# A change to a kernel

A Trainium2 kernel in raw Bass. Each change is traced through the code before it is run; then its result is given, and at the end why.

## The inputs

From the reference program:

~~~python
kernel_name = 'mk_adaln_ffn_d2_seqx_r4_0f5260'
~~~

The reference program's inputs, by name, type and shape:

~~~text
x: float32 [32, 64, 512]
cond_2048: float32 [32, 512]
L0_cond_coupling: float32 [512, 512]
L0_cond_bias: float32 [512]
L0_ffn_w1: float32 [2048, 512]
L0_ffn_w2: float32 [512, 2048]
L1_cond_W_emb: float32 [512, 1024]
L1_cond_b_emb: float32 [1024]
L1_cond_g_norm: float32 [512]
L1_cond_W_qkv: float32 [512, 1536]
L1_cond_g_q: float32 [32]
L1_cond_g_k: float32 [32]
L1_cond_W_out: float32 [512, 512]
L1_ffn_weight: bfloat16 [512, 512]
L1_ffn_bias: bfloat16 [512]
~~~

## The kernel

This version passes the check below. Parts that the changes do not touch are left out, as marked.

~~~python
import concourse.bass as bass
from concourse import mybir
from contextlib import ExitStack
def linear_terms(h, eps, beta, rates):
    def add(*terms):
        out = {}
        for k, d in terms:
            for name, v in d.items():
                out[name] = out.get(name, 0.0) + k * v
        return out
    q = [{"q": 1.0}] + [{f"z{s}": rates[s - 2]} for s in (2, 3, 4)]
    p = [{"p": 1.0}]
    for s in range(3):
        step = rates[s] * eps
        p.append(add((1.0, p[0]), (step, q[s]), (-step * beta, p[s])))
    p_next = add((-1 / 3, p[0]), (1 / 3, p[1]), (2 / 3, p[2]), (1 / 3, p[3]),
                 (rates[3] * eps, q[3]), (-rates[3] * eps * beta, p[3]))
    rest1 = add((-1.0, p[0]))
    rest2 = add((1 / rates[1], q[0]), (-1.0, p[1]))
    rest3 = add((1 / rates[2], q[0]), (-1.0, p[2]))
    rest4 = add((-1 / 3, q[0]), (1 / 3, q[1]), (2 / 3, q[2]), (-rates[3], p[3]))
    return rest1, rest2, rest3, rest4, p_next
def reservoir_ffn_attention_kernel(nc, x, cond, cond_T, coupling_T, bias, w1_T, w2_T, W_emb, b_emb, g_norm,
                                   W_qkv, g_q, g_k, W_out, wf_T, bf, out):
    f32, bf16, f8 = mybir.dt.float32, mybir.dt.bfloat16, mybir.dt.float8e4
    ALU, ACT, AX = mybir.AluOpType, mybir.ActivationFunctionType, mybir.AxisListType.X
    B, T, N = x.shape
    F = w1_T.shape[1]
    P = 128
    J = P // B
    NJ = N // J
    KC = N // P
    FC = F // P
    TS = P // B
    G = T // TS
    STAGES = 4
    SLOTS = TS * STAGES
    D = g_q.shape[0]
    HEADS = N // D
    HR = P // D
    PAIRS = B // 2
    BLOCKS = PAIRS // 4
    H, EPSILON, ALPHA, BETA, CLAMP = 0.01, 0.08, 0.7, 0.8, 20.0
    SHIFT = ALPHA / BETA
    RATE = [H / 2, H / 2, H, H / 6]
    LIN1, LIN2, LIN3, LIN4, PNEXT = linear_terms(H, EPSILON, BETA, RATE)
    LIFT = [1 + 1 / RATE[0], 1.0, 1.0, 1 + 1 / (3 * RATE[3])]
    IN_SCALE = [1.0, RATE[0], RATE[1], RATE[2]]
    ROUND = 12582912.0
    CONSTS = 7
    PIECES, PIECE = 8, KC * F // 8
    SUMS = 4
    x1_dram = nc.dram_tensor("x1_dram", [B, T, N], f32, kind="Internal").ap()
    v_dram = nc.dram_tensor("v_dram", [B, T, N], f32, kind="Internal").ap()
    ctx = ExitStack()
    with ctx:
        def sb(name, shape, dt=f32):
            return ctx.enter_context(nc.sbuf_tensor(name, shape, dt))
        def sem(name):
            return ctx.enter_context(nc.semaphore(name))
        W_c = sb("W_c", [P, KC, N])
        big = sb("big", [P, 16384])
        QT = big[:, 0:8192].rearrange("p (c b t) -> p c b t", c=KC, b=B)
        KT = big[:, 8192:16384].rearrange("p (c b t) -> p c b t", c=KC, b=B)
# ... lines 65 to 71 left out
        W_emb_raw = W_x[:, :, :].rearrange("p c n -> p (c n)")[:, 0:KC * 2 * N].rearrange("p (c n) -> p c n", c=KC)
        W_o = W_c
        wf_raw = sb("wf_raw", [P, KC, N], bf16)
        wf_q = sb("wf_q", [P, KC, N], f8)
        bf_all = sb("bf_all", [P, N], bf16)
        ident, ident_b = sb("ident", [P, P]), sb("ident_b", [P, P], bf16)
        ones = sb("ones", [P, P])
        round_c, unround_c = sb("round_c", [P, 1]), sb("unround_c", [P, 1])
# ... lines 80 to 84 left out
        def carve(words):
            taken[0] += words
            return arena[:, taken[0] - words:taken[0]]
# ... lines 88 to 129 left out
        PT = at_rest[:, 0:1024].rearrange("p (g t) -> p g t", t=P)
# ... lines 131 to 137 left out
        VD = D + 1
        v_ones = sb("v_ones", [P, 2, 2 * 2 * HR, VD])
        row_max, row_recip = sb("row_max", [P, HEADS]), sb("row_recip", [P, 2, HEADS // 2])
        PS = ctx.enter_context(nc.psum_tensor("PS", [P, 8, 512], f32))
        ic = PS[:, 0, 0:NJ]
        HALF = NJ // 2
# ... lines 144 to 148 left out
        names = """ld_coupling ld_state ld_p ld_bias ld_w1 ld_w2 ld_emb ld_cond ld_bemb ld_gnorm ld_wqkv ld_gains
# ... lines 150 to 158 left out
            qk_squared qk_sumsq qk_var qk_rms qk_normed qkT_ps qkT_done v_ready
            qk_loaded0 qk_loaded1 v_loaded0 v_loaded1 ones_ready v_ones_ready logits_ready max_ready shifted exp_ready PT_ps PT_ready o_ps recip_ready
            o_ready oT_ps oT_done wout_ps y_done ymax_step ymax_ps y_factor yq_ready_dve yq_ready_act f_ps f_bf f_bias f_done
            x1_loaded stored passed""".split()
        S = {n: sem(n) for n in names}
        def at(n, level, per, c):
            return n * per + (c - level * per)
        def wait(eng, name, value):
            if isinstance(value, int) and value <= 0:
                return
            eng.wait_ge(S[name], value)
        def hold(eng, *pairs):
            for name, value in pairs:
                wait(eng, name, value)
            eng.sem_inc(S["passed"], 1)
        block = ctx.enter_context(nc.Block())
        def run_groups(eng, group):
            for n in range(3):
                group(n, n)
            with eng.Fori(3, G - 1) as i:
                group(i, 3)
            for n in range(G - 1, G + 3):
                group(n, n)
        def run_pairs(eng, block_of_pairs):
            block_of_pairs(0, 0)
            with eng.Fori(1, BLOCKS - 1) as i:
                block_of_pairs(i, 1)
            block_of_pairs(BLOCKS - 1, BLOCKS - 1)
        def parts(kind):
            return kind < G, kind == G - 1, 1 <= kind <= G, 2 <= kind <= G + 1, 3 <= kind <= G + 2
        def step_of(n, t):
            return n * TS + t
        def slot_of(n, s):
            return n * SLOTS + s
        def halves_of(n, s):
            return n * (2 * SLOTS) + 2 * s
        def half(h):
            return slice(HALF * h, HALF * h + HALF)
        def load_qk(sp, a, m):
            for w, src in enumerate((QT, KT)):
                sp.dma_start(qk_pair[m][:, w, :, :].rearrange("p c (b t) -> p c b t", b=2),
                             src[:, :, bass.ds(a * 2, 2), :]).then_inc(S[f"qk_loaded{m}"], 16)
        def load_v(sp, a, m):
            for e in range(2):
                for b in range(2):
                    sp.dma_start(v_pair[m][T * e:T * e + T, b, :, :],
                                 v_dram[bass.ds(a * 2 + b, 1), :, :].rearrange(
                                     "o t (c e f) -> (o t) c e f", e=2, f=P)[:, :, e, :]
                                 ).then_inc(S[f"v_loaded{m}"], 16)
# ... lines 208 to 210 left out
        def _(sp):
# ... lines 212 to 216 left out
            def load_drive(n):
                if not (isinstance(n, int) and n == 0):
                    hold(sp, ("drive_ready", step_of(n, 0)))
                for j in range(J):
                    sp.dma_start(drive_raw[B * j:B * j + B, :, :],
                                 x[:, bass.ds(n * TS, TS), NJ * j:NJ * j + NJ]).then_inc(S["drive_loaded"], 16)
# ... lines 223 to 230 left out
            sp.dma_start(wf_raw[:, :, :], wf_T.rearrange("(c p) n -> p c n", p=P)).then_inc(S["ld_wf"], 16)
            for r in range(HR):
                sp.dma_start(gain_q[D * r:D * r + D, :], g_q.unsqueeze(1)).then_inc(S["ld_gains"], 16)
                sp.dma_start(gain_k[D * r:D * r + D, :], g_k.unsqueeze(1)).then_inc(S["ld_gains"], 16)
# ... lines 235 to 242 left out
            def group(n, kind):
                rec, last, up, down, att = parts(kind)
                if rec and not last and kind > 0:
                    load_drive(n + 1)
                if kind == G:
                    wait(sp, "ic_ready", G * SLOTS)
                    sp.dma_start(W_o[:, :, :], W_out.rearrange("(c p) n -> p c n", p=P)).then_inc(S["ld_wout"], 16)
                if down:
                    hold(sp, ("x1_ready", at(n, 2, 1, 0)))
                    for t in range(TS):
                        sp.dma_start(x_tok[B * t:B * t + B, :],
                                     x[:, bass.ds(n * TS + (t - 2 * TS), 1), :].rearrange("b t d -> (b t) d")
                                     ).then_inc(S["x_loaded"], 16)
                def gather(t):
                    hold(sp, ("q_clipped", step_of(n, t + 1)))
                    for j in range(J):
                        sp.dma_start(q_tok[B * t:B * t + B, NJ * j:NJ * j + NJ],
                                     q_ring[B * j:B * j + B, t, :]).then_inc(S["q_gathered"], 16)
                if rec:
                    hold(sp, ("q_rounded", at(n, 1, 1, 1)), ("q_absmax", at(n, 1, 1, 1)))
                    gather(0)
                if down:
                    hold(sp, ("x1_ready", at(n, 2, 1, 1)))
                    for t in range(TS):
                        sp.dma_start(x1_dram[:, bass.ds(n * TS + (t - 2 * TS), 1), :].rearrange("b t d -> (b t) d"),
# ... lines 268 to 274 left out
                if att:
                    hold(sp, ("v_ready", at(n, 3, 1, 1)))
                    for t in range(TS):
                        sp.dma_start(v_dram[:, bass.ds(n * TS + (t - 3 * TS), 1), :].rearrange("b t d -> (b t) d"),
# ... lines 279 to 287 left out
            with sp.Fori(0, PAIRS // 2 - 1) as i:
                for m in range(2):
                    hold(sp, ("logits_ready", i * 2 + (m + 1)))
                    load_qk(sp, i * 2 + (m + 2), m)
                    hold(sp, ("v_ones_ready", i * 2 + (m + 1)))
                    load_v(sp, i * 2 + (m + 2), m)
            sp.wait_ge(S["x1_stored"], 16 * TS * G)
            for m in range(2):
                sp.wait_ge(S[f"qk_loaded{m}"], 32 * (PAIRS // 2))
            for part in range(2):
                tiles = slice(part * PAIRS // 2, (part + 1) * PAIRS // 2)
                sp.dma_start(x1_all[:, tiles, :], x1_rows[tiles, :, :].rearrange("a p n -> p a n")
                             ).then_inc(S["x1_loaded"], 16)
            with sp.Fori(0, PAIRS // 2) as i:
                hold(sp, ("f_done", i * 2 + 2))
                sp.dma_start(out_rows[bass.ds(i * 2, 2), :, :].rearrange("a p n -> p a n"),
                             x1_all[:, bass.ds(i * 2, 2), :]).then_inc(S["stored"], 16)
            sp.wait_ge(S["stored"], 16 * (PAIRS // 2))
        @block.gpsimd
        def _(pool):
            nc.gpsimd.memset(ident[:, :], 0.0).then_inc(S["consts_zero"], 1)
            nc.gpsimd.memset(ident_b[:, :], 0.0).then_inc(S["consts_zero"], 1)
            nc.gpsimd.memset(ones[:, :], 1.0).then_inc(S["consts_ready"], 1)
# ... lines 311 to 315 left out
            pool.wait_ge(S["consts_zero"], 2)
            for m in (ident, ident_b):
                nc.gpsimd.affine_select(out=m[:, :], in_=m[:, :], compare_op=ALU.not_equal, fill=1.0, base=0,
                                        pattern=[[-1, P]], channel_multiplier=1).then_inc(S["consts_ready"], 1)
# ... lines 320 to 323 left out
            def add_bias(t):
                nc.gpsimd.tensor_tensor(drive[:, t, :], drive_raw[:, t, :], bias_N[:, :], ALU.add
                                        ).then_inc(S["drive_ready"], 1)
# ... lines 327 to 329 left out
            def scales(name, k, sumsq, mx, width, mean, base):
                nc.gpsimd.tensor_scalar(k[0], sumsq, 1e-24, 1.0 / width, ALU.max, ALU.mult).then_inc(S[name], 1)
                wait(pool, name, base + 1)
                nc.gpsimd.tensor_tensor(k[1], k[0], minus_half[:, 0:1], ALU.pow).then_inc(S[name], 1)
                hold(pool, (name, base + 2))
                nc.gpsimd.tensor_scalar(k[2], mx, k[1], 1e-5, ALU.mult, ALU.max).then_inc(S[name], 1)
                wait(pool, name, base + 3)
                nc.gpsimd.tensor_tensor(k[3], k[2], minus_one[:, :], ALU.pow).then_inc(S[name], 1)
                nc.gpsimd.tensor_scalar(k[5], k[2], 1.0 / 127, mean, ALU.mult, ALU.mult).then_inc(S[name], 1)
                hold(pool, (name, base + 4))
                nc.gpsimd.tensor_scalar(k[4], k[3], 127.0, k[1], ALU.mult, ALU.mult).then_inc(S[name], 1)
            OPS = 15
            def group(n, kind):
                rec, last, up, down, att = parts(kind)
                for s in range(SLOTS):
                    t, stage = divmod(s, STAGES)
                    q = q_ring[:, (t - 1) % TS, :]
                    done = n * (OPS * TS) + t * OPS
                    def op(ins):
                        ins.then_inc(S["pool_rec"], 1)
                    def times(dst, src, k):
                        op(nc.gpsimd.tensor_scalar(dst[:, :], src, float(k), 0.0, ALU.mult, ALU.add))
                    def plus(dst, a, b):
                        return nc.gpsimd.tensor_tensor(dst[:, :], a[:, :], b[:, :], ALU.add)
                    def factor_x1():
                        hold(pool, ("x1_sumsq", at(n, 2, 1, 1)))
                        nc.gpsimd.tensor_scalar(var_x, ss_x, 1.0 / N, 1e-6, ALU.mult, ALU.add).then_inc(S["x1_var"], 1)
                        wait(pool, "x1_var", at(n, 2, 1, 1))
                        wait(pool, "x2_scaled", at(n, 2, 1, 0))
                        nc.gpsimd.tensor_tensor(rms_x, var_x, minus_half[:, 0:1], ALU.pow).then_inc(S["x1_rms"], 1)
                    if rec and stage == 0:
                        if kind == 0 and s == 0:
                            pool.wait_ge(S["ld_state"], 16 * J)
                        hold(pool, ("q_clipped", step_of(n, t)), ("p_ready", step_of(n, t + 1)), ("drive_ready", step_of(n, t + 1)),
                             ("p_a_ready", step_of(n, t)))
                        times(pl[0], p_st[:, :], LIN3["p"])
# ... lines 366 to 372 left out
                        if down and s == 8:
                            factor_x1()
                        hold(pool, ("lin3a_ready", step_of(n, t + 1)))
                        times(pl[1], q, LIN4["q"])
                        wait(pool, "pool_rec", done + 5)
                        op(plus(pl[2], pl[3], pl[0]))
                        wait(pool, "pool_rec", done + 7)
                        op(plus(pl[3], pl[2], pl[1]))
                    if down and not rec and s == 8:
                        factor_x1()
                    if rec and stage == 1:
                        hold(pool, ("state_ready", halves_of(n, s)))
                        times(pl[0], z[2][:, :], LIN4["z2"])
                        times(pl[4], p_st[:, :], PNEXT["p"])
# ... lines 387 to 391 left out
                        op(plus(pl[4], pl[4], pl[1]))
                        hold(pool, ("lin4a_ready", step_of(n, t + 1)), ("pool_rec", done + 13))
                        op(plus(pl[2], pl[4], pl[2]))
                    if rec and stage == 2:
                        hold(pool, ("state_ready", halves_of(n, s)))
                        times(pl[3], z[3][:, :], PNEXT["z3"])
                        wait(pool, "pool_rec", done + 15)
                        plus(p_a, pl[2], pl[3]).then_inc(S["p_a_ready"], 1)
                    if up and s == 3:
                        hold(pool, ("q_sumsq", at(n, 1, 1, 1)), ("q_absmax", at(n, 1, 1, 1)),
                             ("gelu_done", at(n, 1, 4, 0)), ("q_rounded", at(n, 1, 1, 0)))
                        scales("q_scale", k_q, ss_q, mx_q, N, wmean[:, 0:1], at(n, 1, 6, 0))
                    if up and s == 14:
                        hold(pool, ("h_total", at(n, 1, 2, 2)), ("h_rounded", at(n, 1, 4, 0)), ("x1_ready", at(n, 1, 1, 0)))
                        scales("h_scale", k_h, sst_h, mxt_h, F, wmean[:, 1:2], at(n, 1, 6, 0))
                    if rec and not last and stage == 2:
                        hold(pool, ("drive_loaded", n * (16 * J) + 32 * J), ("v2_ready", step_of(n, t + 1)),
                             ("pool_rec", done + 4))
                        add_bias(t)
                    if att and s in (7, 11):
                        w = 0 if s == 7 else 1
                        hs = slice(HEADS * w, HEADS * w + HEADS)
                        hold(pool, ("qk_sumsq", at(n, 3, 2, w + 1)))
                        nc.gpsimd.tensor_scalar(var_qk[:, hs], ss_qk[:, hs], 1.0 / D, 1e-6, ALU.mult,
                                                ALU.add).then_inc(S["qk_var"], 1)
# ... lines 417 to 422 left out
            def with_ones(m):
                nc.gpsimd.tensor_copy(v_ones[:, m, :, 0:D], v_pair[m].rearrange("p b c (r d) -> p (b c r) d", d=D)
                                      ).then_inc(S["v_ones_ready"], 1)
            for m in range(2):
                pool.wait_ge(S[f"v_loaded{m}"], 64)
                with_ones(m)
            with pool.Fori(1, PAIRS // 2) as i:
                for m in range(2):
                    hold(pool, ("o_ps", i * 2 + (m - 1)), (f"v_loaded{m}", i * 64 + 64))
                    with_ones(m)
        @block.scalar
        def _(act):
# ... lines 435 to 438 left out
            def magnitudes(k, i):
                wait(act, ("ld_w1", "ld_w2")[k], 16)
                part = slice(i * (KC * F // SUMS), (i + 1) * (KC * F // SUMS))
                nc.scalar.activation(w_view[:, 8192:16384][:, part], (w1_raw, w2_raw)[k][:, part], ACT.Abs,
                                     accum_out=wsum[:, SUMS * k + i:SUMS * k + i + 1]).then_inc(S["wabs"], 1)
            def signs(k, i):
                wait(act, "w_rounded", PIECES * k + i + 1)
                part = slice(i * PIECE, (i + 1) * PIECE)
                nc.scalar.activation((w_view[:, 0:8192], w_view[:, 8192:16384])[k][:, part],
                                     (w1_raw, w2_raw)[k][:, part], ACT.Sign, bias=unround_c[:, :]
                                     ).then_inc(S["w_ready"], 1)
            def prepare(s):
# ... lines 451 to 462 left out
            def group(n, kind):
                rec, last, up, down, att = parts(kind)
                def round_h(level, c):
                    wait(act, "h_scale", at(n, level, 6, 6))
                    hc = h[:, N * c:N * c + N]
                    nc.scalar.activation(hc, hc, ACT.Identity, scale=k_h[4], bias=round_c[:, :]
                                         ).then_inc(S["h_rounded"], 1)
                def gelu(c):
                    wait(act, "up_ready", at(n, 1, 4, c + 1))
                    wait(act, "h_quant", at(n, 1, 2, 0))
                    if kind == 1:
                        act.wait_ge(S["emb_ps"], 1)
                    nc.scalar.activation(h[:, N * c:N * c + N], ps_up[c % 2], ACT.Gelu, scale=k_q[5]
                                         ).then_inc(S["gelu_done"], 1)
                def square_h(c):
                    wait(act, "gelu_done", at(n, 1, 4, c + 1))
                    wait(act, "h_sumsq", at(n, 1, 4, c))
                    wait(act, "h_total", at(n, 1, 2, 0))
                    nc.scalar.activation(junk_h[:, :], h[:, N * c:N * c + N], ACT.Square, accum_out=ss_h[:, c:c + 1]
                                         ).then_inc(S["h_sumsq"], 1)
                for s in range(SLOTS):
# ... lines 484 to 551 left out
                    if up and s == 15:
                        round_h(1, 0)
                    if rec and not (last and s == SLOTS - 1):
                        for i in range(2):
                            wait(act, "qT_ready", halves_of(n, s + 1) + i + 1)
# ... lines 557 to 560 left out
            def keep_oT(a):
                wait(act, "oT_ps", a + 1)
                nc.scalar.activation(oT[:, :, bass.ds(a * P, P)],
                                     ps_T4.rearrange("p (c t) -> p c t", c=KC), ACT.Copy).then_inc(S["oT_done"], 1)
            def pairs(i, kind):
                for k in range(4):
                    a, m = i * 4 + k, k % 2
                    wait(act, "shifted", a + 1)
                    nc.scalar.activation(expo[m], expo[m], ACT.Exp).then_inc(S["exp_ready"], 1)
                    wait(act, "PT_ps", a + 1)
                    wait(act, "o_ps", a)
                    nc.scalar.activation(PT[:, 0:4, :], ps_T4.rearrange("p (g t) -> p g t", g=4), ACT.Copy
                                         ).then_inc(S["PT_ready"], 1)
                    if not (kind == 0 and k == 0):
                        keep_oT(i * 4 + (k - 1))
            run_pairs(act, pairs)
            keep_oT(PAIRS - 1)
            act.wait_ge(S["y_factor"], 4)
            for part in range(2):
                tokens = slice(part * (B * T // 2), (part + 1) * (B * T // 2))
                for c in (2, 3):
                    nc.scalar.activation(y_q8[:, c, tokens], yT[:, c, tokens], ACT.Copy, scale=y_scale, saturate=False
                                         ).then_inc(S["yq_ready_act"], 1)
            def outputs(i):
                for m in range(4):
                    wait(act, "f_ps", i * 4 + (m + 1))
                    wait(act, "f_done", i * 4 + (m - 1))
                    nc.scalar.activation(y_b[m % 2], PS[:, m, :], ACT.Copy, scale=out_scale).then_inc(S["f_bf"], 1)
# ... lines 589 to 592 left out
        def _(dve):
# ... lines 594 to 600 left out
            def drives(t):
                nc.vector.scalar_tensor_tensor(out=v1[:, :], in0=p_st[:, :], scalar=LIN1["p"], in1=drive[:, t, :],
                                               op0=ALU.mult, op1=ALU.add).then_inc(S["v1_ready"], 1)
                nc.vector.scalar_tensor_tensor(out=v2[:, :], in0=p_st[:, :], scalar=LIN2["p"], in1=drive[:, t, :],
                                               op0=ALU.mult, op1=ALU.add).then_inc(S["v2_ready"], 1)
            drives(0)
            def weight_factor(k):
                wait(dve, "wsum_ps", k + 1)
                nc.vector.tensor_reduce(wtotal[:, k:k + 1], PS[:, (1, 4)[k], 0:SUMS], AX, ALU.add
                                        ).then_inc(S["w_factor"], 1)
                wait(dve, "w_factor", 3 * k + 1)
                nc.vector.tensor_scalar(wmean[:, k:k + 1], wtotal[:, k:k + 1], 1.0 / (N * F), 1e-5, ALU.mult, ALU.max
                                        ).then_inc(S["w_factor"], 1)
                wait(dve, "w_factor", 3 * k + 2)
                nc.vector.reciprocal(wscale[:, k:k + 1], wmean[:, k:k + 1]).then_inc(S["w_factor"], 1)
            def round_weight(k, i):
                wait(dve, "w_factor", 3 * k + 3)
                wait(dve, "wabs", SUMS * (k + 1))
                w = (w1_raw, w2_raw)[k][:, i * PIECE:(i + 1) * PIECE]
                nc.vector.tensor_scalar(w, w, wscale[:, k:k + 1], ROUND, ALU.mult, ALU.add
                                        ).then_inc(S["w_rounded"], 1)
            def prepare(s):
                if 5 <= s < 5 + KC:
                    if s == 5:
                        dve.wait_ge(S["ld_wf"], 16)
                    nc.vector.tensor_reduce(wf_maxes[:, s - 5:s - 4], wf_raw[:, s - 5, :], AX, ALU.max,
                                            apply_absolute_value=True).then_inc(S["wf_step"], 1)
                if s == 9:
                    weight_factor(0)
# ... lines 630 to 664 left out
                if s == 21:
                    dve.wait_ge(S["ld_gains"], 32 * HR)
                    nc.vector.tensor_scalar(gain_q[:, :], gain_q[:, :], float(D) ** -0.5, None, ALU.mult).then_inc(S["gains_ready"], 1)
            def group(n, kind):
                rec, last, up, down, att = parts(kind)
                def clip_q(to, count):
                    nc.vector.tensor_scalar(q_ring[:, to, :], q_raw[:, :], CLAMP, -CLAMP, ALU.min, ALU.max
                                            ).then_inc(S["q_clipped"], 1)
                    wait(dve, "q_clipped", count)
                def recurrence(s):
                    t, stage = divmod(s, STAGES)
                    step = step_of(n, t)
                    if stage == 0 and not (kind == 0 and t == 0):
                        if t == 1:
                            wait(dve, "q_gathered", n * 256)
# ... lines 680 to 684 left out
                    if stage == 0:
                        wait(dve, "v2_ready", step + 1)
                        nc.vector.scalar_tensor_tensor(out=lin2[:, :], in0=cur, scalar=LIN2["q"], in1=v2[:, :],
                                                       op0=ALU.mult, op1=ALU.add).then_inc(S["lin2_ready"], 1)
                    elif stage == 1:
                        wait(dve, "lin3a_ready", step + 1)
                        nc.vector.scalar_tensor_tensor(out=lin3[:, :], in0=cur, scalar=LIN3["z2"], in1=lin3a[:, :],
                                                       op0=ALU.mult, op1=ALU.add).then_inc(S["lin3_ready"], 1)
                    elif stage == 2:
                        wait(dve, "lin4a_ready", step + 1)
                        nc.vector.scalar_tensor_tensor(out=lin4[:, :], in0=cur, scalar=LIN4["z3"], in1=lin4a[:, :],
                                                       op0=ALU.mult, op1=ALU.add).then_inc(S["lin4_ready"], 1)
                    elif not (last and t == TS - 1):
                        wait(dve, "p_a_ready", step + 1)
                        nc.vector.scalar_tensor_tensor(out=p_raw[:, :], in0=cur, scalar=PNEXT["z4"], in1=p_a[:, :],
                                                       op0=ALU.mult, op1=ALU.add).then_inc(S["p_rawed"], 1)
                    wait(dve, "square_ready", slot_of(n, s + 1))
                    nc.vector.scalar_tensor_tensor(out=cubic[:, :], in0=sq[:, :], scalar=LIFT[stage], in1=cur,
                                                   op0=ALU.add, op1=ALU.mult).then_inc(S["cubic_ready"], 1)
                    if stage == 3 and not (last and t == TS - 1):
                        wait(dve, "p_rawed", step + 1)
                        nc.vector.tensor_scalar(p_st[:, :], p_raw[:, :], CLAMP - SHIFT, -CLAMP - SHIFT, ALU.min, ALU.max
# ... lines 707 to 713 left out
                def new_state(s):
                    t, stage = divmod(s, STAGES)
                    if stage == 3 and not (last and t == TS - 1):
                        wait(dve, "drive_ready", step_of(n, t + 2))
                        wait(dve, "p_ready", step_of(n, t + 2))
# ... lines 719 to 722 left out
                    for i in range(2):
# ... lines 724 to 726 left out
                        else:
                            nc.vector.scalar_tensor_tensor(out=new[:, half(i)], in0=ic[:, half(i)], scalar=RATE[3],
                                                           in1=rest[:, half(i)], op0=ALU.mult, op1=ALU.add
                                                           ).then_inc(S["state_ready"], 1)
                    if not (last and s == SLOTS - 1):
                        for i in range(2):
                            wait(dve, "state_ready", halves_of(n, s) + i + 1)
                            nc.vector.transpose(qT[:, half(i)], new[:, half(i)]).then_inc(S["qT_ready"], 1)
                    wait(dve, "state_ready", halves_of(n, s) + 2)
                def ternary_input(c):
                    wait(dve, "h_rounded", at(n, 2, 4, 2 * c + 2))
                    wait(dve, "hT_ps", at(n, 2, 2, 0))
                    cs = slice(F // 2 * c, F // 2 * (c + 1))
                    nc.vector.tensor_scalar(r2[:, cs], h[:, cs], -ROUND, None, ALU.add).then_inc(S["h_quant"], 1)
                def head_sums(w):
                    wait(dve, "qk_squared", at(n, 3, 2, w + 1))
                    wait(dve, "qk_var", at(n, 3, 2, 0))
                    nc.vector.tensor_reduce(ss_qk[:, HEADS * w:HEADS * w + HEADS],
                                            qk_sq[:, w, :].rearrange("p (h d) -> p h d", d=D), AX, ALU.add
                                            ).then_inc(S["qk_sumsq"], 1)
                def head_norm(w):
                    wait(dve, "qk_rms", at(n, 3, 2, w + 1))
                    wait(dve, "qkT_ps", at(n, 3, 2, w))
                    nc.vector.tensor_tensor(qk_n[:, :].rearrange("p (h d) -> p h d", d=D),
                                            ps_qkv[w].rearrange("p (h d) -> p h d", d=D),
                                            rms_qk[:, HEADS * w:HEADS * w + HEADS].unsqueeze(2).broadcast_to([P, HEADS, D]),
                                            ALU.mult).then_inc(S["qk_normed"], 1)
                for s in range(SLOTS):
# ... lines 755 to 760 left out
                    if up and s == 2:
                        wait(dve, "q_gathered", at(n, 1, 256, 256))
                        wait(dve, "q_scale", at(n, 1, 6, 0))
                        nc.vector.tensor_reduce(mx_q, q_tok[:, :], AX, ALU.max, apply_absolute_value=True
                                                ).then_inc(S["q_absmax"], 1)
                    if down and s == 4:
# ... lines 767 to 780 left out
                    if up and s >= 11 and s < 14:
                        for c in (0,) if s == 11 else (1,) if s == 12 else (2, 3):
# ... lines 783 to 785 left out
                            nc.vector.tensor_reduce(mx_h[:, c:c + 1], h[:, N * c:N * c + N], AX, ALU.max,
                                                    apply_absolute_value=True).then_inc(S["h_absmax"], 1)
                    if down and s == 9:
                        wait(dve, "x1_rms", at(n, 2, 1, 1))
# ... lines 790 to 808 left out
            def soften(a1, m):
                logits = PS[:, 0:4, 0:256].rearrange("p r (c k) -> p r c k", k=T)
                wait(dve, "logits_ready", a1)
                nc.vector.tensor_reduce(row_max[:, :].rearrange("p (r c) -> p r c", c=KC), logits, AX, ALU.max
                                        ).then_inc(S["max_ready"], 1)
                wait(dve, "max_ready", a1)
                wait(dve, "PT_ps", a1 - 2)
                nc.vector.tensor_tensor(expo[m][:, :, :].rearrange("p (r c) k -> p r c k", c=KC), logits,
                                        row_max[:, :].rearrange("p (r c) -> p r c", c=KC).unsqueeze(3
                                            ).broadcast_to([P, HR, KC, T]), ALU.subtract).then_inc(S["shifted"], 1)
            def keep_PT(a):
                wait(dve, "PT_ps", a + 1)
                wait(dve, "o_ps", a)
                nc.vector.tensor_copy(PT[:, 4:8, :], PS[:, 5, :].rearrange("p (g t) -> p g t", g=4)
                                      ).then_inc(S["PT_ready"], 1)
            def finish(i, k, kind):
                a = i * 4 + k
                if kind > 0:
                    residual(i * 4 + (k - 4), i - 1, k)
                wait(dve, "o_ps", a + 1)
                nc.vector.reciprocal(row_recip[:, :, :].rearrange("p e (g o) -> p e g o", o=1),
                                     PS[:, 6:8, 0:8 * VD].rearrange("p e (g d) -> p e g d", d=VD)[:, :, :, D:VD]
# ... lines 831 to 833 left out
                for e in range(2):
                    nc.vector.tensor_tensor(
                        o_n[:, :].rearrange("p (c e r d) -> p c e r d", e=2, r=HR, d=D)[:, :, e, :, :],
                        PS[:, 6 + e, 0:8 * VD].rearrange("p (c r d) -> p c r d", r=HR, d=VD)[:, :, :, 0:D],
                        row_recip[:, e, :].rearrange("p (c r) -> p c r", r=HR).unsqueeze(3).broadcast_to([P, 2, HR, D]),
                        ALU.mult).then_inc(S["o_ready"], 1)
            def residual(done, blk, c, bank=5):
                tokens = bass.ds(blk * 512, 512)
                wait(dve, "wout_ps", done + 1)
                nc.vector.tensor_tensor(yT[:, c, tokens], PS[:, bank, :], oT[:, c, tokens], ALU.add
                                        ).then_inc(S["y_done"], 1)
                wait(dve, "y_done", done + 1)
                nc.vector.tensor_reduce(y_maxes[:, bass.ds(done, 1)], yT[:, c, tokens], AX, ALU.max,
                                        apply_absolute_value=True).then_inc(S["ymax_step"], 1)
            def pairs(i, kind):
                for k in range(4):
                    keep_PT(i * 4 + k)
                    if not (kind == BLOCKS - 1 and k == 3):
                        soften(i * 4 + (k + 2), (k + 1) % 2)
                    finish(i, k, kind)
            soften(1, 0)
            run_pairs(dve, pairs)
            for c in range(KC):
                residual(PAIRS - KC + c, BLOCKS - 1, c, (5, 1)[c % 2])
            dve.wait_ge(S["ymax_step"], 16)
            nc.vector.tensor_reduce(y_max, y_maxes, AX, ALU.max).then_inc(S["ymax_step"], 1)
# ... lines 860 to 867 left out
            nc.vector.tensor_scalar(y_maxes, y_maxes, 1.0, None, ALU.mult).then_inc(S["y_factor"], 1)
            for part in range(2):
                tokens = slice(part * (B * T // 2), (part + 1) * (B * T // 2))
                for c in (0, 1):
                    nc.vector.tensor_scalar(y_q8[:, c, tokens], yT[:, c, tokens], y_scale, None, ALU.mult, saturate=False
# ... lines 873 to 884 left out
        def _(pe):
            def mm(o, a, b, start, stop):
                return nc.tensor.matmul(o, a, b, start=start, stop=stop)
            pe.wait_ge(S["consts_ready"], CONSTS)
            pe.wait_ge(S["ld_coupling"], 16 * J)
            def keep_warm():
                mm(PS[:, 7, :], ident[:, :], W_c[:, 0, :], True, True)
            def prepare(s):
                if s in (8, 12):
                    k = 0 if s == 8 else 1
                    pe.wait_ge(S["wabs"], SUMS * (k + 1))
                    mm(PS[:, (1, 4)[k], 0:SUMS], ones[:, :], wsum[:, SUMS * k:SUMS * (k + 1)], True, True
                       ).then_inc(S["wsum_ps"], 1)
                if s == 10:
                    pe.wait_ge(S["wf_step"], KC + 1)
                    mm(PS[0:1, 2, 0:P], wf_max, ident[:, :], True, True).then_inc(S["wf_ps"], 1)
                if s == 12:
                    pe.wait_ge(S["wf_step"], KC + 2)
                    mm(PS[:, 3, 0:1], ones[0:1, :], top[:, 0:1], True, True).then_inc(S["wf_ps"], 1)
                if 10 <= s < 10 + 2 * KC:
                    w, c = divmod(s - 10, KC)
                    if s == 10:
                        pe.wait_ge(S["cond4_ready"], 1)
                        pe.wait_ge(S["ld_emb"], 16)
                    m = mm(PS[:, 5 + w, :], cond4[:, P * c:P * c + P], W_emb_raw[:, c, N * w:N * w + N], c == 0, c == KC - 1)
                    if s == 9 + 2 * KC:
                        m.then_inc(S["emb_ps"], 1)
                elif s < SLOTS + 8 or SLOTS + 11 < s < 2 * SLOTS + 3:
                    keep_warm()
            PRODUCTS = {12: (0, 3), 13: (3, 6), 14: (6, 8), 15: (8, 11), 0: (11, 14), 1: (14, 16), 2: (16, 18),
                        4: (18, 19), 6: (19, 20), 7: (20, 21), 8: (21, 22), 10: (22, 23), 11: (23, 24)}
            DOWN = {3: (0, 5), 4: (5, 8), 5: (8, 14), 6: (14, 16)}
            def group(n, kind):
                rec, last, up, down, att = parts(kind)
                def couple(s):
                    for c in range(KC):
                        if c % 2 == 0:
                            wait(pe, "tanh_ready", halves_of(n, s) + 1 + c // 2)
                        for j in range(J):
                            m = mm(ic[B * j:B * j + B, :], tanhT[:, B * c:B * c + B], W_c[:, c, NJ * j:NJ * j + NJ],
                                   c == 0, c == KC - 1)
                    m.then_inc(S["ic_ready"], 1)
                def transpose_h(k):
                    wait(pe, "h_quant", at(n, 2, 2, k + 1))
                    if k == 0:
                        wait(pe, "qkT_done", at(n, 4, 2, 2))
                    else:
                        wait(pe, "x2T_ready", at(n, 2, 1, 0))
                    for c in range(FC // 2):
                        f = FC // 2 * k + c
                        m = nc.tensor.transpose((ps_T3b, ps_T4b)[k][:, P * c:P * c + P], r2[:, P * f:P * f + P],
                                                ident_b[:, :])
                    m.then_inc(S["hT_ps"], 1)
                def down_part(first, end):
                    if first == 0:
                        wait(pe, "w_ready", 2 * PIECES)
                        wait(pe, "gelu_done", at(n, 2, 4, 4))
                        wait(pe, "hT0_ready", at(n, 2, 1, 1))
                    if first == FC // 2:
                        wait(pe, "hT1_ready", at(n, 2, 1, 1))
                    for c in range(first, end):
                        m = mm(ps_down, hT[:, c, :], w2_q[:, c, :], c == 0, c == FC - 1)
                    if end == FC:
                        m.then_inc(S["down_ready"], 1)
                def up_part(c):
                    if c == 0:
                        wait(pe, "w_ready", PIECES)
                        wait(pe, "r1T_ready", at(n, 1, 1, 1))
                    wait(pe, "gelu_done", at(n, 1, 4, c - 1))
                    if c == 1 and down:
                        wait(pe, "x1_ready", at(n, 2, 1, 1))
                    for k in range(KC):
                        m = mm(ps_up[c % 2], r1T[:, k, :], w1_q[:, k, N * c:N * c + N], k == 0, k == KC - 1)
                    m.then_inc(S["up_ready"], 1)
                def project(level, k):
                    w, (part, c) = k // (2 * KC), divmod(k % (2 * KC), KC)
                    if part == 0 and c == 0:
                        if kind == 2 and w == 0:
                            pe.wait_ge(S["ld_wqkv"], 16)
# ... lines 964 to 966 left out
                        else:
                            wait(pe, "v_ready", at(n, level, 1, 0))
                    features = slice(N // 2 * part, N // 2 * (part + 1))
                    m = mm(ps_qkv[w][:, features], x2T[:, c, :], W_x[:, c, N * w:N * w + N][:, features],
                           c == 0, c == KC - 1)
                    if part == 1 and c == KC - 1:
                        m.then_inc(S["qkv_ready"], 1)
                for s in range(SLOTS):
                    if rec:
                        couple(s)
                    if kind < 3:
                        prepare(SLOTS * kind + s)
                    if down and s in (1, 2):
                        transpose_h(s - 1)
                    if down and s in DOWN:
                        down_part(*DOWN[s])
                    if s in PRODUCTS and (down if s >= 12 else att):
                        for k in range(*PRODUCTS[s]):
                            project(2 if s >= 12 else 3, k)
                    if up and s == 6:
                        wait(pe, "q_quant", at(n, 1, 1, 1))
                        if down:
                            wait(pe, "hT0_ready", at(n, 2, 1, 1))
                        for c in range(KC):
                            m = nc.tensor.transpose(ps_T3b[:, P * c:P * c + P], r1[:, P * c:P * c + P], ident_b[:, :])
                        m.then_inc(S["r1T_ps"], 1)
                    if up and 7 <= s <= 10:
                        up_part(s - 7)
                    if att and s in (9, 14):
                        w = 0 if s == 9 else 1
                        wait(pe, "qk_normed", at(n, 3, 2, w + 1))
                        wait(pe, "qkT_done", at(n, 3, 2, w))
                        if up:
                            wait(pe, "r1T_ready", at(n, 1, 1, 1))
                        if down:
                            wait(pe, "hT0_ready", at(n, 2, 1, 1))
                        for c in range(KC):
                            m = nc.tensor.transpose(ps_T3[:, P * c:P * c + P], qk_n[:, P * c:P * c + P], ident[:, :])
                        m.then_inc(S["qkT_ps"], 1)
                    if down and s == 11:
                        wait(pe, "x2_ready", at(n, 2, 1, 1))
                        wait(pe, "hT1_ready", at(n, 2, 1, 1))
                        for c in range(KC):
                            m = nc.tensor.transpose(ps_T4[:, P * c:P * c + P], x2[:, P * c:P * c + P], ident[:, :])
                        m.then_inc(S["x2T_ps"], 1)
            run_groups(pe, group)
            def logits(a, m, loads):
                wait(pe, f"qk_loaded{m}", loads)
                wait(pe, "shifted", a)
                for c in range(KC):
                    for b in range(2):
                        for r in range(HR):
                            mmr = mm(PS[T * b:T * b + T, r, T * c:T * c + T],
                                     qk_pair[m][D * r:D * r + D, 0, c, T * b:T * b + T],
                                     qk_pair[m][D * r:D * r + D, 1, c, T * b:T * b + T], True, True)
                mmr.then_inc(S["logits_ready"], 1)
            def transposed_exponentials(a, m, residuals):
                wait(pe, "exp_ready", a + 1)
                wait(pe, "oT_done", a - 1)
                wait(pe, "PT_ready", a * 2)
                wait(pe, "y_done", residuals)
                for r in range(HR):
                    for c in range(2):
                        g = 2 * r + c
                        t = nc.tensor.transpose(PS[:, 4 + g // 4, P * (g % 4):P * (g % 4) + P],
                                                expo[m][:, KC * r + 2 * c:KC * r + 2 * c + 2, :].rearrange("p a k -> p (a k)"),
                                                ident[:, :])
                t.then_inc(S["PT_ps"], 1)
            def weighted(a, m):
                wait(pe, "v_ones_ready", a + 1)
                hold(pe, ("o_ready", a * 2))
                for r in range(HR):
                    for c in range(2):
                        g = 2 * r + c
                        for e in range(2):
                            for b in range(2):
                                pr, pc = slice(T * e, T * e + T), slice(T * b, T * b + T)
                                at_c = VD * (HR * c + r)
                                o = mm(PS[pc, 6 + e, at_c:at_c + VD], PT[pr, g, pc],
                                       v_ones[pr, m, 2 * HR * b + HR * c + r, :], True, True)
                o.then_inc(S["o_ps"], 1)
            def transposed_outputs(a):
                wait(pe, "o_ready", a * 2 + 2)
                for c in range(KC):
                    t = nc.tensor.transpose(ps_T4[:, P * c:P * c + P], o_n[:, P * c:P * c + P], ident[:, :])
                t.then_inc(S["oT_ps"], 1)
            def out_projection(blk, c, bank=5):
                for k in range(KC):
                    m = mm(PS[:, bank, :], W_o[:, k, P * c:P * c + P], oT[:, k, bass.ds(blk * 512, 512)], k == 0, k == KC - 1)
                m.then_inc(S["wout_ps"], 1)
            def pairs(i, kind):
                for k in range(4):
                    a, m = i * 4 + k, k % 2
                    transposed_exponentials(a, m, i * 4 + (k - 4) if kind > 0 else 0)
                    if not (kind == BLOCKS - 1 and k == 3):
                        logits(a + 1, (k + 1) % 2, i * 64 + 32 * ((k + 1) // 2 + 1))
                    wait(pe, "PT_ready", a * 2 + 2)
                    if not (kind == 0 and k == 0):
                        transposed_outputs(i * 4 + (k - 1))
                    if kind > 0:
                        wait(pe, "oT_done", i * 4)
                        out_projection(i - 1, k)
                    if kind == 0:
                        wait(pe, "PT_ready", a * 2 + 2)
                        for _ in range(2):
                            mm(PS[:, 5, :], ident[:, :], W_o[:, 0, :], True, True)
                    weighted(a, m)
            logits(0, 0, 32)
            pe.wait_ge(S["ld_wout"], 16)
            run_pairs(pe, pairs)
            pe.wait_ge(S["oT_done"], PAIRS - 1)
            transposed_outputs(PAIRS - 1)
            pe.wait_ge(S["oT_done"], PAIRS)
            for c in range(KC):
                pe.wait_ge(S["y_done"], PAIRS - KC + max(c - 1, 0))
                out_projection(BLOCKS - 1, c, (5, 1)[c % 2])
            pe.wait_ge(S["ymax_step"], 17)
            mm(PS[0:1, 0, 0:P], y_max, ident[:, :], True, True).then_inc(S["ymax_ps"], 1)
            pe.wait_ge(S["ymax_step"], 18)
            mm(PS[:, 1, 0:1], ones[0:1, :], top[:, 1:2], True, True).then_inc(S["ymax_ps"], 1)
            pe.wait_ge(S["wf_step"], 2 * KC + 4)
            pe.wait_ge(S["y_factor"], 1)
            for a in range(PAIRS):
                if a % (PAIRS // 2) == 0:
                    pe.wait_ge(S["yq_ready_dve"], 2 if a == 0 else 4)
                    pe.wait_ge(S["yq_ready_act"], 2 if a == 0 else 4)
                if a >= 4:
                    pe.wait_ge(S["f_bf"], a - 3)
                for c in range(KC):
                    m = mm(PS[:, a % 4, :], y_q8[:, c, P * a:P * a + P], wf_q[:, c, :], c == 0, c == KC - 1)
                m.then_inc(S["f_ps"], 1)
def kernel(**inputs):
    import numpy as _np
    import concourse.bacc as _bacc
    from concourse import mybir as _mybir
    from concourse.bass_utils import run_bass_kernel_spmd as _run
    def laid(name):
        a = _np.asarray(inputs[name])
        return _np.ascontiguousarray(a)
    def turned(name):
        return _np.ascontiguousarray(_np.asarray(inputs[name]).T)
    given = [("x", laid("x")), ("cond", laid("cond_2048")), ("cond_T", turned("cond_2048")),
             ("coupling_T", turned("L0_cond_coupling")), ("bias", laid("L0_cond_bias")),
             ("w1_T", turned("L0_ffn_w1")), ("w2_T", turned("L0_ffn_w2")), ("W_emb", laid("L1_cond_W_emb")),
             ("b_emb", laid("L1_cond_b_emb")), ("g_norm", laid("L1_cond_g_norm")), ("W_qkv", laid("L1_cond_W_qkv")),
             ("g_q", laid("L1_cond_g_q")), ("g_k", laid("L1_cond_g_k")), ("W_out", laid("L1_cond_W_out")),
             ("wf_T", turned("L1_ffn_weight")), ("bf", laid("L1_ffn_bias"))]
    nc = _bacc.Bacc("TRN2", target_bir_lowering=False, num_devices=1)
    arrays, args = {}, []
    for name, a in given:
        arrays[f"in_{name}"] = a
        args.append(nc.dram_tensor(f"in_{name}", a.shape, _mybir.dt.from_np(a.dtype), kind="ExternalInput").ap())
    out = nc.dram_tensor("out_y", given[0][1].shape, _mybir.dt.float32, kind="ExternalOutput").ap()
# ... lines 1120 to 1123 left out
~~~

## The check

Each version is built for the chip and then run in the instruction-level simulator with its race detector on. The run must end, and the outputs must be finite and agree with the reference within bounds. A version can fail by a data race, a semaphore race, a deadlock, NaN or inf, wrong values, a read of memory that it has not written, or a refusal by the build. The simulator fills memory that was never written with NaN and refuses most reads of bytes that still belong to an earlier tile.

## Change 1, to the kernel above

~~~diff
--- before.py
+++ after.py
@@ -1010,16 +1010,18 @@
                             m = nc.tensor.transpose(ps_T4[:, P * c:P * c + P], x2[:, P * c:P * c + P], ident[:, :])
                         m.then_inc(S["x2T_ps"], 1)
             run_groups(pe, group)
-            def logits(a, m, loads):
-                wait(pe, f"qk_loaded{m}", loads)
-                wait(pe, "shifted", a)
-                for c in range(KC):
+            def logits(a, m, loads, chunks=range(KC)):
+                if chunks[0] == 0:
+                    wait(pe, f"qk_loaded{m}", loads)
+                    wait(pe, "shifted", a)
+                for c in chunks:
                     for b in range(2):
                         for r in range(HR):
                             mmr = mm(PS[T * b:T * b + T, r, T * c:T * c + T],
                                      qk_pair[m][D * r:D * r + D, 0, c, T * b:T * b + T],
                                      qk_pair[m][D * r:D * r + D, 1, c, T * b:T * b + T], True, True)
-                mmr.then_inc(S["logits_ready"], 1)
+                if chunks[-1] == KC - 1:
+                    mmr.then_inc(S["logits_ready"], 1)
             def transposed_exponentials(a, m, residuals):
                 wait(pe, "exp_ready", a + 1)
                 wait(pe, "oT_done", a - 1)
@@ -1032,10 +1034,11 @@
                                                 expo[m][:, KC * r + 2 * c:KC * r + 2 * c + 2, :].rearrange("p a k -> p (a k)"),
                                                 ident[:, :])
                 t.then_inc(S["PT_ps"], 1)
-            def weighted(a, m):
-                wait(pe, "v_ones_ready", a + 1)
-                hold(pe, ("o_ready", a * 2))
-                for r in range(HR):
+            def weighted(a, m, rows):
+                if rows[0] == 0:
+                    wait(pe, "v_ones_ready", a + 1)
+                    hold(pe, ("o_ready", a * 2))
+                for r in rows:
                     for c in range(2):
                         g = 2 * r + c
                         for e in range(2):
@@ -1044,33 +1047,45 @@
                                 at_c = VD * (HR * c + r)
                                 o = mm(PS[pc, 6 + e, at_c:at_c + VD], PT[pr, g, pc],
                                        v_ones[pr, m, 2 * HR * b + HR * c + r, :], True, True)
-                o.then_inc(S["o_ps"], 1)
+                if rows[-1] == HR - 1:
+                    o.then_inc(S["o_ps"], 1)
             def transposed_outputs(a):
                 wait(pe, "o_ready", a * 2 + 2)
                 for c in range(KC):
                     t = nc.tensor.transpose(ps_T4[:, P * c:P * c + P], o_n[:, P * c:P * c + P], ident[:, :])
                 t.then_inc(S["oT_ps"], 1)
-            def out_projection(blk, c, bank=5):
-                for k in range(KC):
+            def out_projection(blk, c, bank=5, parts=range(KC)):
+                for k in parts:
                     m = mm(PS[:, bank, :], W_o[:, k, P * c:P * c + P], oT[:, k, bass.ds(blk * 512, 512)], k == 0, k == KC - 1)
-                m.then_inc(S["wout_ps"], 1)
+                if parts[-1] == KC - 1:
+                    m.then_inc(S["wout_ps"], 1)
             def pairs(i, kind):
                 for k in range(4):
                     a, m = i * 4 + k, k % 2
+                    more = not (kind == BLOCKS - 1 and k == 3)
+                    loads = i * 64 + 32 * ((k + 1) // 2 + 1)
+                    def large(part):
+                        if part == 0:
+                            wait(pe, "PT_ready", a * 2 + 2)
+                        if kind > 0:
+                            if part == 0:
+                                wait(pe, "oT_done", i * 4)
+                            out_projection(i - 1, k, parts=(part,))
+                        elif part < 2:
+                            mm(PS[:, 5, :], ident[:, :], W_o[:, 0, :], True, True)
                     transposed_exponentials(a, m, i * 4 + (k - 4) if kind > 0 else 0)
-                    if not (kind == BLOCKS - 1 and k == 3):
-                        logits(a + 1, (k + 1) % 2, i * 64 + 32 * ((k + 1) // 2 + 1))
-                    wait(pe, "PT_ready", a * 2 + 2)
+                    if more:
+                        logits(a + 1, (k + 1) % 2, loads, (0, 1))
+                    large(0)
+                    if more:
+                        logits(a + 1, (k + 1) % 2, loads, (2, 3))
                     if not (kind == 0 and k == 0):
                         transposed_outputs(i * 4 + (k - 1))
-                    if kind > 0:
-                        wait(pe, "oT_done", i * 4)
-                        out_projection(i - 1, k)
-                    if kind == 0:
-                        wait(pe, "PT_ready", a * 2 + 2)
-                        for _ in range(2):
-                            mm(PS[:, 5, :], ident[:, :], W_o[:, 0, :], True, True)
-                    weighted(a, m)
+                    large(1)
+                    weighted(a, m, (0, 1))
+                    large(2)
+                    large(3)
+                    weighted(a, m, (2, 3))
             logits(0, 0, 32)
             pe.wait_ge(S["ld_wout"], 16)
             run_pairs(pe, pairs)
~~~

### Trace

1. The hunks, in order.
 - `logits` gains `chunks`: same banks 0-3, waits `qk_loaded{m}` and `shifted` only for the first chunk, `logits_ready` only after the last.
 - `weighted` gains `rows`: banks 6 and 7, waits `v_ones_ready` and `o_ready` with the first rows, `o_ps` after the last.
 - `out_projection` gains `parts`: one bank (5 in the loop), `wout_ps` after part 3.
 - `pairs` is re-ordered: a local `large(part)` holds the `PT_ready` wait, the `oT_done` wait, the projection pieces and the two warm-up matmuls. Its pieces go between the logits halves, before and after `transposed_outputs`, and around `weighted`.

2. Sizes. `dve.wait_ge(S["ymax_step"], 16)` follows one `ymax_step` increment per residual, so PAIRS is 16 and BLOCKS is 4. `PS[T * b:T * b + T, ...]` slices and `T * e + T` over 128 partitions give T = 64. Banks `r` 0-3 and `PS[:, 6:8, ...]` with g in 0..7 give HR = 4; KC = 4, from `P * c` over 512 columns. So `(0, 1)` and `(2, 3)` cover both the chunks and the rows exactly. `run_pairs` calls `pairs(0, 0)`, then a loop over i = 1, 2 with kind 1, then `pairs(3, 3)`.

3. Split logits. For a + 1, the first call has `chunks[0] == 0` and waits; the second has `chunks[-1] == 3` and increments. One increment per pair, as before. The initial `logits(0, 0, 32)` uses `range(KC)`, whose first and last are 0 and 3, so it still does both. Each matmul has start and stop both True, so nothing accumulates across the gap. The DVE reads banks 0-3 only after `wait(dve, "logits_ready", a1)`, which the last matmul supplies; the tensor engine page of the Trainium skill says matmuls complete in program order, so that single increment covers both halves. This closes.

4. Split weighted. Waits in the first half, `o_ps` on the last matmul. All groups are start and stop True, banks 6 and 7. Between the halves come `large(2)` and `large(3)`, which write bank 5 only. The `PT_ready` value a * 2 + 2 is awaited in `large(0)`, ahead of both halves on the same queue, so `PT` is complete before it is read. Nothing disagrees here.

5. Bank 5 and accumulation. Does another group with `start` enter bank 5 between parts 0 and 3? Between them the PE issues logits (banks 0-3), `transposed_outputs` into `ps_T4`, and `weighted` (6, 7). The definition of `ps_T4` is left out. ScalarE takes PT groups 0-3 from it, and the transposes write those to `PS[:, 4 + g // 4, ...]`, so it is bank 4. The PSUM page clears bits only over the bank written, so the partial sum in bank 5 survives. Bank 5 is read by `keep_PT` before the second `PT_ready` increment, which `large(0)` awaits. No collision is found.

6. Warm-up in block 0. `large(0)` and `large(1)` each issue one `mm(PS[:, 5, :], ...)`, `part < 2`, so two as before. The first comes after `PT_ready` 2a + 2, so both `PT_ready` contributors (ACT on bank 4, DVE on bank 5) have read. Fine.

7. Does the earlier `PT_ready` wait, now ahead of the second logits half, hang in block 0? For a = 0 it needs 2. ACT: Exp after `shifted` 1, copy after `PT_ps` 1, increments. DVE: `soften(1, 0)`, then `keep_PT(0)` after `PT_ps` 1, increments; `soften(2, 1)`, which needs `logits_ready` 2, comes after `keep_PT`. So `PT_ready` reaches 2 without the second half of logits(1). For a = 1, 2, 3 ACT copies PT before `keep_oT(a - 1)`, so the same order holds, and `transposed_outputs(a - 1)` needs only `o_ready` 2a from `finish` of pair a - 1, whose preceding `soften` used logits(a), issued a trip earlier. Block 0 runs to its end.

8. Now the moved `oT_done` wait. In the old code the PE did `transposed_outputs(i * 4 + (k - 1))` and only then `wait(pe, "oT_done", i * 4)`. In the new code the wait is in `large(0)`, under `if kind > 0:` and `if part == 0:`, and `large(0)` precedes `transposed_outputs`. Question: at i = 1, k = 0, who brings `oT_done` to 4?
 - `oT_done` is incremented in `keep_oT(a)`, once per pair, after `wait(act, "oT_ps", a + 1)`.
 - `oT_ps` is incremented once per `transposed_outputs`. In block 0 it is called at k = 1, 2, 3 for pairs 0, 1, 2, so `oT_ps` is 3.
 - ACT in block 0 ran `keep_oT(0)`, `keep_oT(1)`, `keep_oT(2)`: `oT_done` can reach 3.
 - At i = 1, k = 0 ACT comes to `keep_oT(3)` and waits for `oT_ps` 4.
 - The fourth `oT_ps` comes from `transposed_outputs(1 * 4 - 1)` on the PE, which now stands behind `wait(pe, "oT_done", 4)`.
 The PE waits for ACT, ACT waits for the PE. The value is the loop expression `i * 4`, not an int at or below 0, so `wait` issues it.

9. Could another increment break the cycle? The tail waits `oT_done` at PAIRS - 1, calls `transposed_outputs(PAIRS - 1)`, then waits PAIRS. That tallies with exactly one increment of each semaphore per pair, so no spare count exists. The PE issues its stream in order and a wait holds what follows it, so the transposes cannot pass. The other engines do not help: DVE in `finish` of pair 4 at kind 1 calls `residual(0, 0, 0)`, which awaits `wout_ps` 1, itself behind the PE wait.

10. For k = 1, 2, 3 of the same block, the count i * 4 would already have been met; only k = 0 is circular, and it is the first trip of the runtime loop. Lines left out of `finish` and `prepare` raise neither `oT_done` nor `oT_ps`.

11. Weighing. The bank 5 accumulation split, the split signals and the new `PT_ready` position all close. The `oT_done` wait ahead of the transpose that feeds it is certain on every schedule, and nothing earlier in block 0 was found to fail. The forecast is that the run stops at pair 4 with the PE waiting for `oT_done` 4 and ACT for `oT_ps` 4: a deadlock.

Verdict before the run: it deadlocks (chance of passing: 2 in 100).

### Result

The version deadlocked.

~~~text
DeadlockException: Deadlock detected!
simulate(): machine quiescent with 6 timeline(s) still parked — deadlock:
  Core 0: PE waits for ACT, ACT waits for PE.
  The program has branches, so an instruction said to be still to come may never run.
  Core 0: PE is stuck at I-8803 (FusedRegOps, just before kernel.py:887): oT_done (Sem206) is 3 and must be >= 4. ACT I-2769 (Activation, kernel.py:563) would add 1, but comes 1 instruction after I-8774, where ACT is stuck; 8 more instructions would add to it.
  Core 0: ACT is stuck at I-8774 (FusedRegOps, just before kernel.py:563): oT_ps (Sem205) is 3 and must be >= 4. PE I-7905 (Matmult, kernel.py:1055) would add 1, but comes 22 instructions after I-8803, where PE is stuck; 8 more instructions would add to it.
  Core 0: PL is stuck at I-8764 (FusedRegOps, just before kernel.py:424): o_ps (Sem202) is 4 and must be >= 5. PE I-7961 (Matmult, kernel.py:887) would add 1, but comes 61 instructions after I-8803, where PE is stuck; 7 more instructions would add to it.
  Core 0: SP is stuck at I-495 (EventSemaphore, just before kernel.py:199): logits_ready (Sem196) is 5 and must be >= 6. PE I-7896 (Matmult, kernel.py:887) would add 1, but comes 17 instructions after I-8803, where PE is stuck; 6 more instructions would add to it.
  Core 0: DVE is stuck at I-4959 (TensorReduce, kernel.py:812): logits_ready (Sem196) is 5 and must be >= 6. PE I-7896 (Matmult, kernel.py:887) would add 1, but comes 17 instructions after I-8803, where PE is stuck; 6 more instructions would add to it.
~~~

## Trying a fix

Step 8 found it: PE's stop at `oT_done` 3, needing 4, is the wait in `large(0)` at i = 1, k = 0; ACT's `oT_ps` 3, needing 4, awaits `transposed_outputs(3)`. Those transposes must follow `PT_ready`, which frees bank 4, and precede the `oT_done` wait.

~~~diff
--- before.py
+++ after.py
@@ -1068,4 +1068,6 @@
                         if part == 0:
                             wait(pe, "PT_ready", a * 2 + 2)
+                            if kind > 0 and k == 0:
+                                transposed_outputs(i * 4 + (k - 1))
                         if kind > 0:
                             if part == 0:
@@ -1080,5 +1082,5 @@
                     if more:
                         logits(a + 1, (k + 1) % 2, loads, (2, 3))
-                    if not (kind == 0 and k == 0):
+                    if k > 0:
                         transposed_outputs(i * 4 + (k - 1))
                     large(1)
~~~

At k = 0 the transposes now raise `oT_ps` to 4i before the PE waits for `oT_done` 4i, and each pair still gets one call. Their `o_ready` 8i comes from `finish` of pair 4i - 1, whose `soften` needs only the logits of pair 4i, issued earlier, so the unissued half of the next logits closes no cycle. Bank 5 stays private between parts. The remaining risk is a race at a bank whose view is left out; that seems small. Chance of passing: 93 in 100.

The patched version passed the check.

The run confirms the two edits together, in the simulator and not on a chip. The patch cures the fault. At k = 0 of blocks 1 to 3 the transposes now stand inside `large(0)`, between its `PT_ready` wait and its `oT_done` wait, and ahead of the second logits half. The cause's "bank 4" rests on the left-out definition of `ps_T4`.

## Why change 1 failed

The rule comes from the code: a wait holds everything that follows it on its engine, so any instruction on that same engine that the awaited count depends on, directly or through another engine, has to stand before the wait. Before the change `transposed_outputs(i * 4 + (k - 1))` stood ahead of `wait(pe, "oT_done", i * 4)`. The debugging page of the Trainium skill lists unsatisfiable semaphore waits as a cause of hangs, so a chip would likely hang as well (not run).

The trace in hindsight. The forecast was right, and step 8 decided it. Step 9 names `residual(0, 0, 0)` in `finish` as DVE's dependence; that wait exists, but DVE parks earlier, in the `tensor_reduce` of `soften(6, 1)`. The first run also bears out step 7: block 0 did finish with the earlier `PT_ready` wait. Step 5 inferred the bank of `ps_T4`, whose definition is left out, and the deadlock said nothing about the split accumulation in bank 5. The patched version ran to its end with that split in place and passed.

To carry over. When a wait moves earlier on an engine, count the increments it needs at the first trip of each loop block, and follow them through the other engine back to any producer the wait now stands in front of.
